# A change to a kernel

A Trainium2 kernel in raw Bass for eight cores. Each change is traced through the code before it is run; then its result is given, and at the end why.

## The inputs

The reference program's inputs, by name, type and shape, before any split over the cores:

~~~text
L0_attn_hidden_states: float32 [8, 2048, 1024]
L0_attn_Wq: float32 [256, 1024]
L0_attn_Wk: float32 [256, 1024]
L0_attn_Wv: float32 [1024, 1024]
L0_attn_Wo: float32 [1024, 1024]
L0_attn_g_weight: float32 [64]
L0_ffn_W1: float32 [4096, 1024]
L0_ffn_b1: float32 [4096]
L0_ffn_W2: float32 [1024, 4096]
L0_ffn_b2: float32 [1024]
~~~

## The kernel

This version passes the check below. Parts that the changes do not touch are left out, as marked.

~~~python
import contextlib
import math
import numpy as np
import concourse.bass as bass
import concourse.mybir as mybir
from concourse.bass_utils import run_bass_kernel_spmd
F32 = mybir.dt.float32
BF16 = mybir.dt.bfloat16
AF = mybir.ActivationFunctionType
ALU = mybir.AluOpType
AX = mybir.AxisListType.X
T = 2048
D = 1024
E = 64
FF = 4096
NT = 16
KD = 8
NI = 32
NJ = 32
SC = 1.0 / math.sqrt(32.0)
BI = 4.0 / math.sqrt(32.0)
KB = 1024
SBUF_BASE = 16512
EMPTIED_BY = {"q": "D", "k": "D", "qk": "D", "qg": "A", "qv": "AD", "s": "A",
              "vk": "AD", "v": "A", "kx": "A", "q2": "A", "vv": "A", "v1": "A", "t": "A",
              "wo": "D", "th": "D"}
TH_SLOT = 26
def ln_tile(i):
    return {0: 5, 1: 6, 2: 8, 3: 9}.get(i, i + 7 if i <= 8 else None)
LN_LATE = {0: 4, 2: 7, 4: 10}
def turned_first(i):
    t = ln_tile(i - 1) if i else None
    return () if t is None else (t,)
def turned_late(i):
    return (LN_LATE[i],) if i in LN_LATE else ()
def own_unit(n):
    if 16 <= n < 28:
        return ("kx", n)
    return ("v", n) if n % 16 == 15 else ("vk", n)
# ... lines 40 to 53 left out
def side_value(B):
    return {2: 18, 3: 22, 5: 26}[B]
def value_unit(n):
    if not 16 <= n < 28:
        return own_unit(n)
    m, r = divmod(n - 16, 4)
    return (("vv", n), ("vv", n - 1), ("qv", (2, 3, 5)[m]), ("v1", n))[r]
def square_unit(B):
    return ("qv" if B in (2, 3, 5) else "qg", B)
N_FIRST = 17
N_SETUP = 26
# ... lines 65 to 83 left out
UNITS = unit_table()
UID = {u: n for n, u in enumerate(UNITS)}
A_DONE = []
D_DONE = []
# ... lines 88 to 90 left out
PAIR_NO = [(n - UID[("s", 31)]) % 2 for n in range(len(UNITS))]
# ... lines 92 to 95 left out
LAST_ON_PAIR = [max([m for m in range(n) if PAIR_NO[m] == PAIR_NO[n]], default=None)
                for n in range(len(UNITS))]
LOADS = [("a1", n) for n in range(16)] + [("t1", n) for n in range(12)]
# ... lines 99 to 101 left out
LID = {x: n for n, x in enumerate(LOADS)}
STG = [n % 2 for n in range(28)] + [None] * (len(LOADS) - 28)
# ... lines 104 to 107 left out
ORD = [STG[:n + 1].count(STG[n]) for n in range(len(LOADS))]
GP_Q = {3: 1, 6: 2, 10: 3, 14: 4, 18: 5, 22: 6, 26: 7}
GP_LOADS = {8: [0, 1], 25: [16], 26: [17], 30: [18]}
# ... lines 111 to 114 left out
T_PE = 4
# ... lines 116 to 118 left out
def updates(i):
    return i + 1 if i < 15 else i
NU = 16
NG = 2 * NU
PRODUCTS = ("P1", "P7", "P5", "P6", "P2", "P4", "P3")
def up_order():
    order = []
    for g in range(NG):
        for name in PRODUCTS:
            if name not in ("P7", "P4"):
                order.append((g, name))
            elif g >= 2:
                order.append((g - 1, name))
        if g == 0:
            order += [(0, "P7"), (0, "P4")]
    return order + [(NG - 1, "P7"), (NG - 1, "P4")]
UP_NO = {x: n + 1 for n, x in enumerate(up_order())}
DOWN_NO = {}
for _q in (0, 1):
    for _b in ("C11", "C12", "C21", "C22"):
        DOWN_NO[(_q, _b)] = len(DOWN_NO) + 1
for _q in range(2, 8):
    for _b in ("P1", "P5", "P6", "P2", "P7", "P3", "P4"):
        DOWN_NO[(_q, _b)] = len(DOWN_NO) + 1
OUT = []
# ... lines 144 to 149 left out
COPIED = [n for n in range(32) if n // 4 not in (1, 7)]
COPY_NO = {n: k + 1 for k, n in enumerate(COPIED)}
def out_no(q, name):
    return 4 * q + [x[0] for x in OUT[4 * q:4 * q + 4]].index(name)
LAST_OF = {"C11": "P2", "C22": "P7", "C12": "P3", "C21": "P4"}
ROW_SUM_AT = {21: "T1", 23: "T2", 25: "T4", 27: "T3"}
SIGN_AT = {22: 0, 24: 1, 26: 2, 28: 3, 29: 4, 30: 5, 31: 6}
def build_program():
    nc = bass.Bass("TRN2", target_bir_lowering=False)
    x_d = nc.dram_tensor("x", [T, D], F32, kind="ExternalInput").ap()
    wqk_d = nc.dram_tensor("wqk", [2, 128, KD, 256], F32, kind="ExternalInput").ap()
    wv_d = nc.dram_tensor("wv", [2, KD, 128, 512], F32, kind="ExternalInput").ap()
    wo_d = nc.dram_tensor("wo", [KD, 2, 128, 512], F32, kind="ExternalInput").ap()
    g_d = nc.dram_tensor("g128", [128, 1], F32, kind="ExternalInput").ap()
    w1_d = nc.dram_tensor("w1r", [16, 4, 128, 512], F32, kind="ExternalInput").ap()
    b1_d = nc.dram_tensor("b1r", [128, 32], F32, kind="ExternalInput").ap()
    w2_d = nc.dram_tensor("w2r", [16, 4, 128, 512], F32, kind="ExternalInput").ap()
    b2_d = nc.dram_tensor("b2r", [1, D], F32, kind="ExternalInput").ap()
    out_d = nc.dram_tensor("out", [T, D], F32, kind="ExternalOutput").ap()
    h_scr = nc.dram_tensor("h_scr", [NJ, 128, 4, 256], BF16, kind="Internal").ap()
    def at(name, shape, dt, off_kb):
        return nc.alloc_sbuf_tensor_at(name, shape, dt,
                                       offset=SBUF_BASE + int(off_kb * KB))
# ... lines 173 to 178 left out
    tx = {("T1", 0): at("tx10", [128, 4, 4, 128], BF16, 60),
          ("T2", 0): at("tx20", [128, 4, 4, 128], BF16, 76),
          ("T4", 0): at("tx40", [128, 4, 4, 128], BF16, 200),
          ("T1", 1): at("tx11", [128, 4, 4, 128], BF16, 84),
          ("T2", 1): at("tx21", [128, 4, 4, 128], BF16, 88),
          ("T4", 1): at("tx41", [128, 4, 4, 128], BF16, 48)}
    hP = [at("hP0", [128, 4, 16, 2, 128], BF16, 148),
          at("hP1", [128, 4, 16, 2, 128], BF16, 116)]
    hst = at("hst", [128, 2, 1024], BF16, 80)
    s5 = at("s5", [128, 2, 512], F32, 180)
    u2 = at("u2", [128, 2, 512], F32, 184)
    stg2 = [at(f"sta{n}", [128, 2048], F32, kb) for n, kb in enumerate((100, 108, 188))]
    w2r_at = (188, 192, 196, 72, 100, 104, 108, 112, 76, 84, 88, 92, 96, 64, 68, 80)
    wr = [at(f"wr{u}", [128, 4, 512], BF16, kb) for u, kb in enumerate(w2r_at)]
    tw = {"T1": at("tw1", [128, 16, 512], BF16, 0),
          "T2": at("tw2", [128, 16, 512], BF16, 16),
          "T4": at("tw4", [128, 16, 512], BF16, 48)}
    hS = {"S1": at("hS1", [128, 16, 128], BF16, 200),
          "S2": at("hS2", [128, 16, 128], BF16, 184),
          "S4": at("hS4", [128, 16, 128], BF16, 32)}
    ds5 = at("ds5", [128, 512], F32, 180)
    du2 = at("du2", [128, 512], F32, 182)
    ob = at("ob", [128, 4, 512], F32, 36)
    ld = [at(f"ld{n}", [128, 512], F32, kb) for n, kb in enumerate((205.5, 44, 46))]
    rst = at("rst", [128, 3, D], F32, 64)
    wqk = at("wqk_sb", [128, 2, KD, 256], BF16, 76)
    wv = at("wv_sb", [128, 2, KD, 512], BF16, 84)
    xr = at("xr", [128, 4, D], F32, 60)
    xn_tm = at("xn_tm", [128, 2, D], BF16, 200)
    ident = at("ident", [128, 128], BF16, 196.25)
    hio = at("hio", [128, 8], F32, 48.25)
    htmp = at("htmp", [128, 8], F32, 48.5)
    hmask = at("hmask", [128, 8], F32, 48.75)
    wo = at("wo_sb", [128, KD, D], BF16, 100)
    yT = at("yT", [128, NT, KD, 128], BF16, 116)
    qblk = at("qblk", [128, 2, 8, 512], BF16, 148)
    qkT = at("qkT", [128, 2, 2, 512], BF16, 164)
    vk = at("vk", [128, 2, 1024], BF16, 168)
    v2 = at("v2", [128, 12, 512], BF16, 48)
    kf0 = at("kf0", [128, 2, 8, 8, 16], BF16, 172)
# ... lines 219 to 228 left out
    KX = at("KX", [128, 8, 64], BF16, 196.5)
# ... lines 230 to 236 left out
    C_G, C_EPS, C_BI, C_Z, C_O, C_J = 0, 1, 2, 3, 4, 12
# ... lines 238 to 240 left out
    C_ST = 80
    C_MV = 104
    C_SD = 108
    C_RC = 110
    C_SS = 112
    C_SR = 128
    C_RI = 144
    C_ONES = 256
    def cc(col, n=1):
        return consts[:, col:col + n]
    nc.const_aps.register(F32, 0.0, cc(C_Z))
    nc.const_aps.register(F32, 1.0, cc(C_O))
    pSS = nc.alloc_psum_tensor("pSS", [128, 1024], F32)
    pST = nc.alloc_psum_tensor("pST", [128, 1024], F32)
    pY = nc.alloc_psum_tensor("pY", [128, 1024], F32)
    pW = nc.alloc_psum_tensor("pW", [128, 1024], F32)
    def set_of(g):
        return (pSS, pST) if g == 0 or g % 2 else (pW, pY)
    def set_before(g):
        return {0: None, 1: 0, 2: None}.get(g, g - 2)
    def up_bank(g, name):
        v, w = set_of(g)
        return {"C11": v[:, 0:512], "C12": v[:, 512:1024],
                "C21": w[:, 0:512], "C22": w[:, 512:1024]}[name]
    def down_bank(q, name):
        v, w = (pSS, pST) if q % 2 else (pW, pY)
        return {"C11": v[:, 0:512], "C12": v[:, 512:1024],
                "C21": w[:, 0:512], "C22": w[:, 512:1024]}[name]
    def h_part(q, u, par, half):
        return hP[u // 8][:, q % 4, 2 * (u % 8) + par, half, :]
    def h_parts(q, jh, par, half):
        return hP[jh][:, q % 4, par:16:2, half, :]
    def bank(key, half=0):
        t = (pSS, pW, pY)[PAIR_NO[UID[key]]]
        return t[:, 512 * half:512 * half + 512]
    def banks(key):
        return (pSS, pW, pY)[PAIR_NO[UID[key]]][:]
    ctx = contextlib.ExitStack()
    def S(name):
        return ctx.enter_context(nc.semaphore(name))
    class Ring:
        def __init__(self, name, k):
            self.s = [S(f"{name}{n}") for n in range(k)]
        def inc(self, dma, i):
            dma.then_inc(self.s[i % len(self.s)], 16)
        def wait_done(self, e, i):
            e.wait_ge(*ring_done(self, i))
    dC = S("dC"); dB2 = S("dB2"); dX = Ring("dX", 4); dA2 = Ring("dA2", 3)
    dQK = [S("dQK0"), S("dQK1")]; dV0 = [S("dV0a"), S("dV0b")]; dV1 = [S("dV1a"), S("dV1b")]; dWO = S("dWO")
    dQS = S("dQS"); dQP = S("dQP"); dQR = S("dQR"); dLD = Ring("dLD", 3)
    dRS = Ring("dRS", 3); dO = Ring("dO", 4);
    dL = [S(f"dL{n}") for n in range(6)]
    sIO = S("sIO"); gMK = S("gMK"); sMS = S("sMS"); sSU = S("sSU")
    sLB = S("sLB"); sLA = S("sLA"); sLS = S("sLS"); sLR = S("sLR"); sXN = S("sXN")
    pWU = S("pWU"); pYD = S("pYD"); pU = S("pU")
    pYT = S("pYT"); pTH = S("pTH"); pT = S("pT"); pP = S("pP"); pD = S("pD"); pDU = S("pDU")
    aT = S("aT"); aYT = S("aYT"); aW = S("aW"); aYS = S("aYS"); aRS = S("aRS"); aS0 = S("aS0")
    sA1 = S("sA1"); sA1D = S("sA1D"); sA2 = [S("sA2a"), S("sA2d")]; sSG = S("sSG"); sRW = S("sRW"); aG = S("aG")
    aSD = S("aSD"); aS5 = S("aS5"); aU2 = S("aU2")
    aDS = S("aDS"); aE = S("aE"); aD5 = S("aD5"); aDU = S("aDU")
    dQM = S("dQM"); dW = S("dW"); dKF = S("dKF"); dRD = S("dRD"); dRC = S("dRC")
    dNM = S("dNM"); dS1 = S("dS1"); sTR = S("sTR"); sTH = S("sTH"); sTC = S("sTC")
    sT1 = S("sT1"); sT2 = S("sT2"); sTA = S("sTA")
    dRB = S("dRB");  dOE = S("dOE"); dRU = S("dRU")
    dC12 = S("dC12"); dC22 = S("dC22"); sTS = S("sTS")
    sWA = S("sWA"); sWS = S("sWS"); sTW = S("sTW"); sTWA = S("sTWA"); sHA = S("sHA")
    sH = {"S1": S("sH1"), "S2": S("sH2"), "S3": S("sH3"), "S4": S("sH4")}
    dHS = [S("dHS0"), S("dHS1")]; dHL = Ring("dHL", 16)
    class Waits:
        def __init__(self, e):
            self.e = e
            self.met = {}
        def unmet(self, pairs):
            return [(s, v) for s, v in pairs if self.met.get(s.name, 0) < v]
        def wait_ge(self, s, v):
            if self.unmet([(s, v)]):
                self.e.wait_ge(s, v)
                self.met[s.name] = v
        def ahead(self, *pairs):
            left = self.unmet(pairs)
            for s, v in left[:-1]:
                self.wait_ge(s, v)
            return left[-1] if left else None
        def on(self, ins, pair):
            if pair is not None and self.unmet([pair]):
                ins._wait_ge(*pair)
                self.met[pair[0].name] = pair[1]
            return ins
    def loaded(key):
        n = LID[key]
        return dL[STG[n]], 16 * ORD[n]
    def filled(key):
        return pWU, UID[key] + 1
    def emptied(key):
        pairs = []
        if "A" in EMPTIED_BY[key[0]]:
            pairs.append((aW, A_DONE[UID[key]]))
        if "D" in EMPTIED_BY[key[0]]:
            pairs.append((dW, D_DONE[UID[key]]))
        return pairs
    def left_by(key):
        m = LAST_ON_PAIR[UID[key]]
        return [] if m is None else emptied(UNITS[m])
    def turned_pair(t):
        return (aT, t + 1) if t < T_PE else emptied(("t", t))[0]
    def ring_done(ring, i):
        return ring.s[i % len(ring.s)], 16 * (i // len(ring.s) + 1)
    def made(g, name):
        return pP, UP_NO[(g, name)]
    def down_made(q, name):
        return pD, DOWN_NO[(q, name)]
    def unit_filled(e, key):
        e.wait_ge(*filled(key))
    def unit_emptied(e, key):
        for s, v in emptied(key):
            e.wait_ge(s, v)
    def q_ready(e, B):
        unit_emptied(e, ("qk" if B else "q", B))
    TURN = (pW, pSS, pST, pY)
    def product(e, g, name):
        e.wait_ge(pP, UP_NO[(g, name)])
    def down_product(e, q, name):
        e.wait_ge(pD, DOWN_NO[(q, name)])
    def evicted(e, q, name):
        e.wait_ge(dOE, out_no(q, name) + 1)
    def bank_left(e, q, name):
        n = out_no(q, name)
        if n in COPY_NO:
            e.wait_ge(aE, COPY_NO[n])
        else:
            e.wait_ge(dOE, n + 1)
    def turned(e, t):
        if t < T_PE:
            e.wait_ge(aT, t + 1)
        else:
            unit_emptied(e, ("t", t))
    Q_SHARE = 4
    def values(n):
        return v2[:, n - 16, :] if 16 <= n < 28 else vk[:, n % 2, 0:512]
    def q_block(e, B, heads, done):
        q_ready(e, B)
        for h in heads:
            e.dma_start(out=qblk[16 * h:16 * h + 16, B % 2, h, :],
                        in_=qkT[16 * h:16 * h + 16, B % 2, 0, :]).then_inc(done, 16)
    def sync_stream(e):
        def x_in(t):
            dX.inc(e.dma_start(out=xr[:, t % 4, :],
                               in_=x_d[t * 128:(t + 1) * 128, :]), t)
        def x_next(t):
            e.wait_ge(sXN, t + 1)
            if t == 0:
                e.wait_ge(dQK[0], 16)
            elif t <= 2:
                e.wait_ge(dV0[t - 1], 16)
            if t + 4 < NT:
                x_in(t + 4)
# ... lines 397 to 400 left out
        def q_raw(B):
            q_ready(e, B)
            for g in range(2):
                e.dma_start(out=qf1[64:128, B % 2, g, :],
                            in_=qkT[64 * g:64 * g + 64, B % 2, 0, :]).then_inc(dQR, 16)
        def res_out(c):
            unit_emptied(e, ("wo", 16 + c))
            dRS.inc(e.dma_start(out=out_d[c * 128:(c + 1) * 128, :],
                                in_=rst[:, c % 3, :]), c)
        for t in range(3):
# ... lines 411 to 415 left out
        for i in range(NI):
            if i and i in LN_LATE:
                x_next(LN_LATE[i])
            if ln_tile(i) is not None:
                x_next(ln_tile(i))
            if side_unit(i) is not None and side_unit(i)[0] == "qk":
                q_block(e, i // 4 + 1, range(8 - Q_SHARE), dQS)
                q_raw(i // 4 + 1)
# ... lines 424 to 427 left out
        def a2_in(n):
            if n >= 3:
                e.wait_ge(sA2[(n - 3) % 2], (n - 3) // 2 + 1)
            else:
                unit_filled(e, ("wo", 31))
            dA2.inc(e.dma_start(
                out=stg2[n % 3][:].rearrange("p (m f) -> p m f", m=4, f=512),
                in_=w2_d[n].rearrange("m p f -> p m f")), n)
        for n in range(16):
            a2_in(n)
        def row_in(n):
            name, t, dh = OUT[n]
            if n in (1, 2):
                e.wait_ge(sT2, 16)
            if n >= 3:
                e.wait_ge(dOE, n - 2)
            dLD.inc(e.dma_start(out=ld[n % 3][:],
                                in_=x_d[t * 128:(t + 1) * 128,
                                        dh * 512:(dh + 1) * 512]), n)
        unit_emptied(e, ("wo", 31))
        for n in range(32):
            row_in(n)
        for n in range(28, 32):
            dO.wait_done(e, n)
    def gp_stream(e):
        e.iota(tio[:].rearrange("p a b -> p (a b)"), [[1, 128]], base=0,
               channel_multiplier=-1,
               allow_small_or_imprecise_dtypes=True).then_inc(sIO, 1)
        e.iota(hio[:], [[-16, 8]], base=0, channel_multiplier=1,
               allow_small_or_imprecise_dtypes=True).then_inc(sIO, 1)
        e.iota(mio[:, 0, :], [[-8, 4]], base=0, channel_multiplier=1,
               allow_small_or_imprecise_dtypes=True).then_inc(sIO, 1)
        e.iota(mio[:, 1, :], [[-16, 4]], base=-64, channel_multiplier=1,
               allow_small_or_imprecise_dtypes=True).then_inc(sIO, 1)
        e.wait_ge(sSU, N_FIRST)
        e.memset(m1[:], 0.0).then_inc(sMS, 1)
        e.memset(kf1[:].rearrange("p a g t -> p (a g t)"), 1.0).then_inc(sMS, 1)
        e.memset(qf1[:].rearrange("p a g t -> p (a g t)"), 1.0).then_inc(sMS, 1)
        e.memset(qblk[:, 1, :, :].rearrange("p h t -> p (h t)").bitcast(F32),
                 0.0).then_inc(sMS, 1)
# ... lines 468 to 475 left out
        def wo_in(n):
            e.dma_start(
                out=wo[:, 2 * n:2 * n + 2, :].rearrange("p k (h f) -> p (k h) f",
                                                        h=2, f=512),
                in_=wo_d[2 * n:2 * n + 2].rearrange("k h p f -> p (k h) f")
            ).then_inc(dWO, 16)
        def load(n):
# ... lines 483 to 494 left out
            if kind == "t2" and u in (8, 9):
                product(e, NG - 1, "P4")
            src = w1_d[u] if kind in ("a1", "t1") else w2_d[u]
            e.dma_start(out=stg[STG[n]][:].rearrange("p (m f) -> p m f", m=4, f=512),
# ... lines 499 to 520 left out
        for par in range(2):
            e.wait_ge(dHS[par], 16 * NU)
        def h_back(q, part):
            down_product(e, q, "C22" if q < 2 else "P4")
            jh, j0 = part // 2, 8 * (part % 2)
            dHL.inc(e.dma_start(
                out=hP[jh][:, q, j0:j0 + 8, :, :].rearrange("p j h t -> p j (h t)"),
                in_=h_scr[16 * jh + j0:16 * jh + j0 + 8, :, q, :].rearrange(
                    "j p x -> p j x")), 4 * q + part)
        def final_out(n):
            name, t, dh = OUT[n]
            e.wait_ge(dOE, n + 1)
            dO.inc(e.dma_start(out=out_d[t * 128:(t + 1) * 128,
                                         dh * 512:(dh + 1) * 512],
                               in_=ob[:, n % 4, :], accum_op=ALU.add), n)
        for c in (13, 14, 15):
            dRS.wait_done(e, c)
        for n in range(32):
            final_out(n)
            if n in (7, 11, 15, 19):
                for part in range(4):
                    h_back(n // 4 - 1, part)
    def vec_stream(e):
        w = Waits(e)
        su = [0]
        def pub(ins):
            su[0] += 1
            ins.then_inc(sSU, 1)
        def fence():
            e.wait_ge(sSU, su[0])
        def ln_a(t):
            s6 = C_ST + 12 * (t % 2)
            w.on(e.bn_stats(cc(s6, 6), xr[:, t % 4, 0:512]),
                 ring_done(dX, t)).then_inc(sLB, 1)
            e.bn_stats(cc(s6 + 6, 6), xr[:, t % 4, 512:1024]).then_inc(sLB, 1)
            w.on(e.bn_aggr(cc(C_MV + 2 * (t % 2), 2), cc(s6, 12)),
                 (sLB, 2 * t + 2)).then_inc(sLA, 1)
        def ln_b(t):
            w.on(e.reciprocal(cc(C_RC + t % 2), cc(C_SD + t % 2)),
                 (sLS, t + 1)).then_inc(sLR, 1)
            free = []
            if t >= T_PE + 2:
                free = [filled(("t", t - 2))]
            elif t >= 2:
                free = [(pT, t - 1)]
            p = w.ahead(*free, (sLR, t + 1))
            w.on(e.tensor_scalar(xn_tm[:, t % 2, :], xr[:, t % 4, :],
                                 cc(C_MV + 2 * (t % 2)), cc(C_RC + t % 2),
                                 ALU.subtract, ALU.mult), p).then_inc(sXN, 1)
# ... lines 570 to 582 left out
        pub(e.scalar_tensor_tensor(hmask[:], hio[:], 15.0, htmp[:], ALU.is_le,
                                   ALU.mult))
        pub(e.tensor_reduce(Bh[:], Ix[:, :, 0:16], AX, ALU.add))
        pub(e.tensor_copy(L0[:, :, 0, :], Ix[:, :, 0:16]))
        ixw = Ix[:, :, 1:17]
# ... lines 588 to 629 left out
        def empty_first(kind, half):
            w.on(e.tensor_copy(qkT[:, 0, half, :], bank((kind, 0))),
                 filled((kind, 0))).then_inc(dW, 1)
        def empty_qk(B):
            w.on(e.tensor_copy(qkT[:, B % 2, :, :].rearrange("p a t -> p (a t)"),
                               banks(("qk", B))), filled(("qk", B))).then_inc(dW, 1)
        def empty_kx(n):
            key = own_unit(n)
            if key[0] == "vk":
                w.on(e.tensor_copy(vk[:, n % 2, 512:1024], bank(key, 1)),
                     filled(key)).then_inc(dW, 1)
        def empty_v(B):
            w.on(e.tensor_copy(values(side_value(B)), bank(("qv", B), 1)),
                 filled(("qv", B))).then_inc(dW, 1)
# ... lines 644 to 672 left out
        def rms_and_scale(i):
            b = i % 2
            ri = cc(C_RI + 8 * b, 8)
            w.on(e.reciprocal(ri, cc(C_SR + 8 * b, 8)), (aRS, i + 1)).then_inc(dRC, 1)
            turned_out = [(pYT, i - 1)] if i >= 2 else []
            p = w.ahead(*turned_out, (dRC, i + 1))
            w.on(e.tensor_tensor(
                ytm[:, b, :].rearrange("p (h f) -> p h f", h=8, f=E),
                pY[:, 512 * b:512 * b + 512].rearrange("p (h f) -> p h f", h=8, f=E),
                ri.unsqueeze(2).broadcast_to([128, 8, E]), ALU.mult), p).then_inc(dNM, 1)
        def square_sums(i):
            b = i % 2
            w.on(e.tensor_reduce(cc(C_SS + 8 * b, 8),
                                 ysq[:].rearrange("p (h f) -> p h f", h=8, f=E),
                                 AX, ALU.add), (aYS, i + 1)).then_inc(dRD, 1)
        def empty_wo(i):
            c = i - 16
            sent = [ring_done(dRS, c - 3)] if c >= 3 else [(dB2, 16)]
            p = w.ahead(*sent, filled(("wo", i)))
            w.on(e.tensor_tensor(rst[:, c % 3, :], banks(("wo", i)), b2bc[:],
                                 ALU.add), p).then_inc(dW, 1)
        def abs_sum(key, col):
            w.on(e.tensor_reduce(cc(col), stg[STG[LID[key]]][:], AX, ALU.add,
                                 apply_absolute_value=True), loaded(key)).then_inc(sA1D, 1)
        def sum_part(i):
            if i in A1_SLOT and A1_SLOT.index(i) in A1_DVE:
                n = A1_SLOT.index(i)
                abs_sum(("a1", n), C_A1 + n)
        def abs_sum2(n):
            w.on(e.tensor_reduce(cc(C_A2 + n), stg2[n % 3][:], AX, ALU.add,
                                 apply_absolute_value=True),
                 ring_done(dA2, n)).then_inc(sA2[1], 1)
        def threshold(src, n, col):
            e.tensor_scalar(cc(C_TH), src, 1.0 / (FF * D), 1e-8, ALU.mult,
                            ALU.max).then_inc(sTH, 1)
            e.wait_ge(sTH, n + 1)
            e.tensor_scalar(cc(col), cc(C_TH), 0.5, None, ALU.mult).then_inc(sTC, 1)
            e.tensor_scalar(cc(col + 1), cc(C_TH), -0.5, None,
                            ALU.mult).then_inc(sTC, 1)
            e.wait_ge(sTC, 2 * n + 2)
        tern = [0]
        def ternary(dst, key, col, done, part=slice(0, 2048)):
            src = stg[STG[LID[key]]][:, part]
            dst = dst[:, part]
            w.on(e.tensor_single_scalar(dst, src, cc(col + 1), ALU.is_lt),
                 loaded(key)).then_inc(sTA, 1)
            tern[0] += 1
            last = w.on(e.scalar_tensor_tensor(dst, src, cc(col), dst, ALU.is_gt,
                                               ALU.subtract), (sTA, tern[0]))
            if part.stop == 2048:
                last.then_inc(done, 1)
        def ternary1(u, part=slice(0, 2048)):
            if u == 1:
                unit_filled(w, own_unit(31))
            if u == 2:
                for c in (13, 14, 15):
                    dRS.wait_done(w, c)
            if u >= 3:
                product(w, 2 * (u - 3) + 1, "P4")
            ternary(w1c[u % 3][:, 0:4, :].rearrange("p m f -> p (m f)"),
                    ("t1", u), C_T1, sT1, part)
        def sums1(u):
            c = w1c[u % 3]
            w.on(e.tensor_tensor(c[:, 4, :], c[:, 2, :], c[:, 3, :], ALU.add),
                 (sT1, u + 1)).then_inc(sWA, 1)
            w.on(e.tensor_tensor(c[:, 5, :], c[:, 4, :], c[:, 0, :], ALU.subtract),
                 (sWA, 2 * u + 1)).then_inc(sWA, 1)
            e.tensor_tensor(c[:, 2, :], c[:, 0, :], c[:, 2, :], ALU.subtract)
            w.on(e.tensor_tensor(c[:, 6, :], c[:, 1, :], c[:, 5, :], ALU.subtract),
                 (sWA, 2 * u + 2)).then_inc(sWS, 1)
        def ternary2(u):
            p = w.ahead(loaded(("t2", u)), (sSG, u + 1))
            dst = wr[u][:].rearrange("p j f -> p (j f)")
            w.on(e.scalar_tensor_tensor(dst, stg[STG[LID[("t2", u)]]][:], cc(C_T2), dst,
                                        ALU.is_gt, ALU.min), p).then_inc(sT2, 1)
        def row_sum(name, p):
# ... lines 749 to 763 left out
            w.on(e.tensor_tensor(out, x, y, ALU.subtract),
                 (sTS, no) if no not in (0, 4) else None).then_inc(sTS, 1)
        def add12(g):
            p = w.ahead((aU2, g + 1), made(g, "P3"))
            b = up_bank(g, "C12")
            w.on(e.tensor_tensor(b, b, u2[:, g % 2, :], ALU.add), p).then_inc(dC12, 1)
        def add22(g):
            m = set_before(g)
            read = [(aG, 2 * m + 2)] if m is not None else []
            p = w.ahead(*read, (aS5, g + 1), made(g, "P7"))
            w.on(e.tensor_tensor(up_bank(g, "C22"), up_bank(g, "C21"), s5[:, g % 2, :],
                                 ALU.add), p).then_inc(dC22, 1)
        empty_first("q", 0)
        p, = emptied(("q", 0))
# ... lines 778 to 783 left out
        for i in range(NI):
            B = i // 4
# ... lines 786 to 828 left out
            if i == TH_SLOT - 1:
                e.wait_ge(sA1, len(A1_ACT))
                e.wait_ge(sA1D, len(A1_DVE))
                e.tensor_reduce(cc(C_S1), cc(C_A1, 16), AX, ALU.add).then_inc(sTR, 1)
            if i == TH_SLOT:
                unit_filled(w, ("th", 0))
# ... lines 835 to 851 left out
        for g in range(2, NG):
# ... lines 853 to 864 left out
            if g == 20:
                e.wait_ge(sA2[0], 8)
                e.wait_ge(sA2[1], 8)
                e.tensor_reduce(cc(C_S2), cc(C_A2, 16), AX, ALU.add).then_inc(sTR, 1)
            if g == 21:
                e.wait_ge(pTH, 1)
# ... lines 871 to 891 left out
        def own_sum(ins):
            hs[0] += 1
            ins.then_inc(sHA, 1)
        def sums_h(q, name):
            if q >= 4:
                for part in range(4):
                    dHL.wait_done(e, 4 * (q - 4) + part)
            if q > 2:
                down_product(e, q - 1, {"S1": "P5", "S2": "P6", "S4": "P3",
                                        "S3": "P6"}[name])
            e.wait_ge(sHA, hs[0])
            for jh in range(2):
                a11, a12 = (h_parts(q, jh, par, 0) for par in range(2))
                a21, a22 = (h_parts(q, jh, par, 1) for par in range(2))
                s1, s2, s4 = (hS[k][:, 8 * jh:8 * jh + 8, :] for k in ("S1", "S2", "S4"))
                if name == "S1":
                    ins = e.tensor_tensor(s1, a21, a22, ALU.add)
                elif name == "S2":
                    ins = e.tensor_tensor(s2, s1, a11, ALU.subtract)
                elif name == "S3":
                    ins = e.tensor_tensor(a21, a11, a21, ALU.subtract)
                else:
                    ins = e.tensor_tensor(s4, a12, s2, ALU.subtract)
                own_sum(ins)
            e.wait_ge(sHA, hs[0])
            e.sem_inc(sH[name], 1)
        done = 0
        for u in range(len(SIGN_AT), NU):
            ternary2(u)
            while done < 2 * (u - 7):
# ... lines 922 to 924 left out
        for name in ("S1", "S2", "S3", "S4"):
            sums_h(2, name)
        for u in range(NU):
            sums2(u, "T4")
        def out_part(n):
            q = n // 4
            name, t, dh = OUT[n]
            r = ob[:, n % 4, :]
            if n in COPY_NO:
                full = [(aE, COPY_NO[n])]
            else:
                full = [ring_done(dO, n - 4), down_made(q, name if q < 2 else LAST_OF[name])]
            src = r if n in COPY_NO else down_bank(
                q, "C21" if q >= 2 and name == "C22" else name)
            if q >= 2 and name in ("C22", "C12"):
                kept, done, no = ((ds5, aD5, 1) if name == "C22" else (du2, aDU, 2))
                p = w.ahead((done, q - 1), *full)
                w.on(e.tensor_tensor(r, src, kept[:], ALU.add), p).then_inc(dRU, 1)
                full = [(dRU, 2 * (q - 2) + no)]
                src = r
            p = w.ahead(ring_done(dLD, n), *full)
            w.on(e.tensor_tensor(r, src, ld[n % 3][:], ALU.add), p).then_inc(dOE, 1)
        for n in range(4):
            out_part(n)
            for u in range(4 * n, 4 * n + 4):
                sums2(u, "T3")
        for n in range(4, 8):
            out_part(n)
        for q in range(2, 8):
            more = q + 1 < 8
            if more:
                sums_h(q + 1, "S1")
                sums_h(q + 1, "S2")
                sums_h(q + 1, "S3")
            out_part(4 * q)
            out_part(4 * q + 1)
            out_part(4 * q + 2)
            if more:
                sums_h(q + 1, "S4")
            out_part(4 * q + 3)
    def sca_stream(e):
        w = Waits(e)
        w.wait_ge(sSU, 4)
        e.activation(cc(C_J), cc(C_Z), AF.Sqrt)
        def ln_sqrt(t):
            w.on(e.activation(cc(C_SD + t % 2), cc(C_MV + 2 * (t % 2) + 1), AF.Sqrt,
                              bias=cc(C_EPS)), (sLA, t + 1)).then_inc(sLS, 1)
        def empty_own(n):
            key = own_unit(n)
            if key[0] in ("vk", "v"):
                ins = e.copy(vk[:, n % 2, 0:512], bank(key))
            else:
                ins = e.copy(vk[:, n % 2, 512:1024], bank(key))
            w.on(ins, filled(key)).then_inc(aW, 1)
        def empty_turned(t):
            w.on(e.copy(xnT[:, t, :, :].rearrange("p k f -> p (k f)"),
                        banks(("t", t))), filled(("t", t))).then_inc(aW, 1)
        def features_q(n):
            w.on(e.activation(qf0[:, n % 2, :, :].rearrange("p h f -> p (h f)"),
                              banks(("q2", n)), AF.Square),
                 filled(("q2", n))).then_inc(aW, 1)
# ... lines 986 to 999 left out
        def rms_sqrt(i):
            w.on(e.activation(cc(C_SR + 8 * (i % 2), 8), cc(C_SS + 8 * (i % 2), 8),
                              AF.Sqrt, scale=1.0 / E, bias=cc(C_EPS)),
                 (dRD, i + 1)).then_inc(aRS, 1)
        def abs_sum(key, col, done):
            buf = stg[STG[LID[key]]][:]
            w.on(e.activation(buf, buf, AF.Abs, accum_out=cc(col)),
                 loaded(key)).then_inc(done, 1)
        def sum_part(i):
            if i in A1_SLOT and A1_SLOT.index(i) in A1_ACT:
                n = A1_SLOT.index(i)
                abs_sum(("a1", n), C_A1 + n, sA1)
        def empty_y(i):
            w.on(e.mul(yT[:, i % 16, 4 * (i // 16):4 * (i // 16) + 4, :].rearrange(
                           "p b t -> p (b t)"),
                       pY[:, 512 * (i % 2):512 * (i % 2) + 512], cc(C_G)),
                 (pYT, i + 1)).then_inc(aYT, 1)
        def turn_out(t):
            w.on(e.copy(xnT[:, t, :, :].rearrange("p k f -> p (k f)"),
                        TURN[t][:]), (pT, t + 1)).then_inc(aT, 1)
# ... lines 1020 to 1063 left out
        def seed(g):
            free = []
            if g == 2:
                free = emptied(("wo", 30))
            elif g:
                free = [(aG, 2 * set_before(g) + 2)]
            p = w.ahead(*free, made(g, "P1"))
            w.on(e.copy(up_bank(g, "C21"), up_bank(g, "C11")), p).then_inc(aSD, 1)
        def keep5(g):
            p = w.ahead(*([(dC22, g - 1)] if g >= 2 else []), made(g, "P5"))
            w.on(e.copy(s5[:, g % 2, :], up_bank(g, "C12")), p).then_inc(aS5, 1)
        def keep_u2(g):
            p = w.ahead(*([(dC12, g - 1)] if g >= 2 else []), made(g, "P6"))
            w.on(e.copy(u2[:, g % 2, :], up_bank(g, "C21")), p).then_inc(aU2, 1)
        def gelu(g, par):
            u, p = g // 2, g % 2
# ... lines 1080 to 1090 left out
        def abs_sum2(n):
            buf = stg2[n % 3][:]
            w.on(e.activation(buf, buf, AF.Abs, accum_out=cc(C_A2 + n)),
                 ring_done(dA2, n)).then_inc(sA2[0], 1)
        def sign2(u):
            if u == 0:
# ... lines 1097 to 1099 left out
            if u == 3:
                for c in (13, 14, 15):
                    dRS.wait_done(w, c)
            if u in (4, 5):
                w.wait_ge(sT2, 4)
# ... lines 1105 to 1108 left out
            if u == 15:
                for par in range(2):
                    w.wait_ge(dHS[par], 16 * NU)
            w.on(e.activation(wr[u][:].rearrange("p j f -> p (j f)"),
                              stg[STG[LID[("t2", u)]]][:], AF.Sign,
                              bias=cc(C_T2)), loaded(("t2", u))).then_inc(sSG, 1)
        def spill(g, par):
            if g % 2:
                e.wait_ge(aG, 2 * g + 1 + par)
                e.dma_start(out=h_scr[g - 1 + par].rearrange("p k x -> p (k x)"),
                            in_=hst[:, par, :]).then_inc(dHS[par], 16)
        def copy_out(n):
            q = n // 4
            name = OUT[n][0]
            p = w.ahead(ring_done(dO, n - 4) if n >= 4 else (sT2, 16),
                        down_made(q, name if q < 2 else LAST_OF[name]))
            src = "C21" if q >= 2 and name == "C22" else name
            w.on(e.copy(ob[:, n % 4, :], down_bank(q, src)), p).then_inc(aE, 1)
        seed(0)
        keep5(0)
# ... lines 1129 to 1157 left out
        for q in range(2, 8):
# ... lines 1159 to 1163 left out
            else:
                w.wait_ge(dC22, NG)
            w.on(e.copy(ds5[:], down_bank(q, "C12")), down_made(q, "P5")).then_inc(aD5, 1)
            if q > 2:
                evicted(w, q - 1, "C12")
            w.on(e.copy(du2[:], down_bank(q, "C21")), down_made(q, "P6")).then_inc(aDU, 1)
            for n in range(4 * q, 4 * q + 4):
                if q < 7:
                    copy_out(n)
    def ten_stream(e):
        w = Waits(e)
        def proj_q_or_k(dst, B, o, p=None):
            hf, t0 = B // 4, 4 * (B % 4)
            for kd in range(KD):
                mm = w.on(e.matmul(dst, wqk[:, hf, kd, o:o + 128],
                                   xnT[:, t0:t0 + 4, kd, :],
                                   start=(kd == 0), stop=(kd == KD - 1)), p)
            return mm
        def proj_v(dst, n, free=()):
            hf, c = n // 16, n % 16
            p = w.ahead(*((sem, 16) for sem in (dV0, dV1)[hf]), turned_pair(c), *free)
            for kd in range(KD):
                mm = w.on(e.matmul(dst, xnT[:, c, kd, :], wv[:, hf, kd, :],
                                   start=(kd == 0), stop=(kd == KD - 1)), p)
            return mm
# ... lines 1189 to 1201 left out
        def spread_q(n):
            key = ("q2", n)
            B, c4 = n // 4, n % 4
            p = w.ahead(*emptied(("qk" if B else "q", B)), *left_by(key))
            for h in range(8):
                mm = w.on(e.matmul(banks(key)[:, 128 * h:128 * h + 128],
                                   L0[:, h, :, :].rearrange("p o i -> p (o i)"),
                                   qkT[:, B % 2, 0, 128 * c4:128 * c4 + 128],
                                   start=True, stop=True), p)
            mm.then_inc(pWU, 1)
        def turn(dst, t, free=()):
            p = w.ahead((sXN, t + 1), *free)
            for kd in range(KD):
                mm = w.on(e.matmul(dst[:, 128 * kd:128 * kd + 128],
                                   xn_tm[:, t % 2, 128 * kd:128 * kd + 128], ident[:],
                                   start=True, stop=True), p)
            return mm
        def turn_y(i):
            for k in range(4):
                mm = w.on(e.matmul(pY[:, 512 * (i % 2) + 128 * k:512 * (i % 2) + 128 * k + 128],
                                   ytm[:, i % 2, 128 * k:128 * k + 128], ident[:],
                                   start=True, stop=True), (dNM, i + 1))
            mm.then_inc(pYT, 1)
        def turn_unit(t):
            turn(banks(("t", t)), t, left_by(("t", t))).then_inc(pWU, 1)
        def first(kind, o):
            p = w.ahead((dQK[0], 16), turned_pair(3))
            proj_q_or_k(bank((kind, 0)), 0, o, p).then_inc(pWU, 1)
# ... lines 1230 to 1287 left out
        def y_within(i):
            b = i % 2
            yb = pY[:, 512 * b:512 * b + 512]
            for h in range(8):
                mm = w.on(e.matmul(yb[:, E * h:E * h + E], Am[:, b, h, :],
                                   values(i)[:, E * h:E * h + E], start=False, stop=True,
                                   skip_group_check=True), (gMK, i + 1))
            mm.then_inc(pYD, 1)
# ... lines 1296 to 1309 left out
        def proj_out(i):
            key = ("wo", i)
            c = i - 16
            free = [] if i == 30 else left_by(key)
            p = w.ahead((dWO, 64), (aYT, 32 if i == 30 else i + 1), *free)
            for dh in range(2):
                for k in range(KD):
                    mm = w.on(e.matmul(bank(key, dh), yT[:, c, k, :],
                                       wo[:, k, 512 * dh:512 * dh + 512],
                                       start=(k == 0), stop=(k == KD - 1)), p)
            mm.then_inc(pWU, 1)
# ... lines 1321 to 1326 left out
        for i in range(NI):
# ... lines 1328 to 1358 left out
            if i == TH_SLOT:
                p = w.ahead(*left_by(("th", 0)), (sTR, 1))
                w.on(e.matmul(bank(("th", 0))[:, 0:1], consts[:, C_ONES:C_ONES + 128],
                              cc(C_S1), start=True, stop=True), p).then_inc(pWU, 1)
        def up(g, name):
            u, p = g // 2, g % 2
            m = set_before(g)
            waits = []
            if name == "P1":
                waits = [(sT1, u + 1)]
                if g == 0:
                    waits += emptied(("s", 31))
                elif g == 2:
                    waits += emptied(("wo", 31))
                else:
                    waits += [(aG, 2 * m + 1)]
            elif name == "P5":
                waits = [(sWS, u + 1)]
                if g < 2:
                    waits += [(sTS, 4 * g + 4)]
            elif name == "P4":
                waits = [(dC22, g + 1)]
            elif name == "P6":
                waits = [(aSD, g + 1)]
            elif name == "P3":
                waits = [(aS5, g + 1)]
            elif name == "P7":
                waits = [(aU2, g + 1)]
            elif name == "P2" and g == 21:
                w.wait_ge(aG, 2 * m + 2)
                w.wait_ge(sTR, 2)
                e.matmul(up_bank(g, "C22")[:, 0:1], consts[:, C_ONES:C_ONES + 128],
                         cc(C_S2), start=True, stop=True).then_inc(pTH, 1)
            dst = up_bank(g, {"P1": "C11", "P2": "C11", "P5": "C12", "P3": "C12",
                              "P6": "C21", "P7": "C21", "P4": "C21"}[name])
            blk = {"P1": 0, "P2": 1, "P3": 6, "P4": 3, "P5": 4, "P6": 5, "P7": 2}[name]
            a, b = slice(8 * p, 8 * p + 4), slice(8 * p + 4, 8 * p + 8)
            last = w.ahead(*waits)
            for kd in range(4):
                if name == "P1":
                    rows = xnT[:, a, kd, :]
                elif name == "P2":
                    rows = xnT[:, a, 4 + kd, :]
                elif name == "P3":
                    rows = xnT[:, b, 4 + kd, :]
                elif name == "P7":
                    rows = xnT[:, b, kd, :]
                else:
                    rows = tx[({"P5": "T1", "P6": "T2", "P4": "T4"}[name], p)][:, :, kd, :]
                mm = w.on(e.matmul(dst, w1c[u % 3][:, blk, 128 * kd:128 * kd + 128], rows,
                                   start=(kd == 0 and name in ("P1", "P5")),
                                   stop=(kd == 3), skip_group_check=True), last)
            mm.then_inc(pP, 1)
        for g in range(NG):
            for name in PRODUCTS:
                if name not in ("P7", "P4"):
                    up(g, name)
                elif g >= 2:
                    up(g - 1, name)
            if g == 0:
# ... lines 1419 to 1421 left out
                proj_out(30)
                up(0, "P4")
                proj_out(31)
        up(NG - 1, "P7")
        def plain(q, u):
            last = w.ahead((sT2, u + 1),
                           *([(aG, 2 * NG - 2 + 2 * q)] if u == 0 else []))
            for par in range(2):
                for half in range(2):
                    for dh in range(2):
                        name = (("C11", "C12"), ("C21", "C22"))[half][dh]
                        mm = w.on(e.matmul(down_bank(q, name), h_part(q, u, par, half),
                                           wr[u][:, 2 * par + dh, :],
                                           start=(u == 0 and par == 0),
                                           stop=(u == NU - 1 and par == 1),
                                           skip_group_check=True), last)
                        if u == NU - 1 and par == 1:
                            mm.then_inc(pD, 1)
            if q == 1 and u < NU - 1:
                mm.then_inc(pDU, 1)
        for blk in range(4):
            for q in range(2):
                for u in range(4 * blk, 4 * blk + 4):
                    plain(q, u)
                    if q == 0 and u == 0:
                        up(NG - 1, "P4")
        def down(q, name):
            if name == "P1":
                bank_left(w, q - 2, "C11")
                if q >= 4:
                    for part in range(4):
                        dHL.wait_done(w, 4 * (q - 4) + part)
            elif name == "P5":
                bank_left(w, q - 2, "C12")
                w.wait_ge(sH["S1"], q - 1)
            elif name == "P6":
                w.wait_ge(aDS, q - 1)
                w.wait_ge(sH["S2"], q - 1)
            elif name == "P7":
                w.wait_ge(aDU, q - 1)
                w.wait_ge(sH["S3"], q - 1)
            elif name == "P3":
                w.wait_ge(aD5, q - 1)
                w.wait_ge(sH["S4"], q - 1)
            elif name == "P4":
                bank_left(w, q, "C22")
            dst = down_bank(q, {"P1": "C11", "P2": "C11", "P5": "C12", "P3": "C12",
                                "P6": "C21", "P7": "C21", "P4": "C21"}[name])
            for u in range(NU):
                p = None
                if q == 2 and name in ("P6", "P7", "P4"):
                    p = (sTW, u + 1 + {"P6": 0, "P4": 16, "P7": 32}[name])
                elif q == 2 and name == "P5":
                    p = (sTWA, u + 1)
                cols = {"P1": wr[u][:, 0, :], "P2": wr[u][:, 2, :], "P3": wr[u][:, 3, :],
                        "P7": wr[u][:, 1, :], "P5": tw["T1"][:, u, :],
                        "P6": tw["T2"][:, u, :], "P4": tw["T4"][:, u, :]}[name]
                rows = {"P1": h_part(q, u, 0, 0), "P2": h_part(q, u, 1, 0),
                        "P4": h_part(q, u, 1, 1), "P7": h_part(q, u, 0, 1),
                        "P5": hS["S1"][:, u, :], "P6": hS["S2"][:, u, :],
                        "P3": hS["S4"][:, u, :]}[name]
                mm = w.on(e.matmul(dst, rows, cols,
                                   start=(u == 0 and name in ("P1", "P5")),
                                   stop=(u == NU - 1), skip_group_check=True), p)
            mm.then_inc(pD, 1)
        for q in range(2, 8):
            for name in ("P1", "P5", "P6", "P2", "P7", "P3", "P4"):
                down(q, name)
    with ctx:
        with nc.Block() as block:
            block.sync(sync_stream)
            block.tensor(ten_stream)
            block.vector(vec_stream)
            block.scalar(sca_stream)
            block.gpsimd(gp_stream)
    return nc
def kernel(L0_attn_hidden_states, L0_attn_Wq, L0_attn_Wk, L0_attn_Wv,
           L0_attn_Wo, L0_attn_g_weight, L0_ffn_W1, L0_ffn_b1, L0_ffn_W2,
           L0_ffn_b2):
    def f32(a):
        return np.asarray(a, dtype=np.float32)
    def packed(a):
        return np.ascontiguousarray(a)
# ... lines 1505 to 1510 left out
    g128 = packed(np.tile(f32(L0_attn_g_weight), 2).reshape(128, 1))
# ... lines 1512 to 1527 left out
~~~

## The check

Each version is built for the chip and then run in the instruction-level simulator with its race detector on. The run must end, and the outputs must be finite and agree with the reference within bounds. A version can fail by a data race, a semaphore race, a deadlock, NaN or inf, wrong values, a read of memory that it has not written, or a refusal by the build. The simulator fills memory that was never written with NaN and refuses most reads of bytes that still belong to an earlier tile. The race detector takes semaphore waits and drains, with what follows from them, as order. Queue order serves between TensorE's matmuls and transposes, except in the row-tile case below; on another engine it does not order a compute instruction's write after an earlier compute instruction's read, whatever the distance. It also counts as data races, when nothing orders them, two engines on one PSUM bank and 32-partition quadrant, reads included; two matmuls from different row tiles of one tiling mode into one bank and quadrant; and two Pool instructions in which different Q7 cores both read or both write the same 16 partitions, the cores being counted from each operand's start partition. A wait on an engine's compute instruction covers its earlier compute instructions. Most reads of SBUF or PSUM bytes last written under another tensor's name are refused, padding included.

## Change 1, to the kernel above

~~~diff
--- before.py
+++ after.py
@@ -200,6 +200,7 @@
     du2 = at("du2", [128, 512], F32, 182)
     ob = at("ob", [128, 4, 512], F32, 36)
     ld = [at(f"ld{n}", [128, 512], F32, kb) for n, kb in enumerate((205.5, 44, 46))]
+    la = at("la", [128, 512], F32, 148)
     rst = at("rst", [128, 3, D], F32, 64)
     wqk = at("wqk_sb", [128, 2, KD, 256], BF16, 76)
     wv = at("wv_sb", [128, 2, KD, 512], BF16, 84)
@@ -306,6 +307,7 @@
     sWA = S("sWA"); sWS = S("sWS"); sTW = S("sTW"); sTWA = S("sTWA"); sHA = S("sHA")
     sH = {"S1": S("sH1"), "S2": S("sH2"), "S3": S("sH3"), "S4": S("sH4")}
     dHS = [S("dHS0"), S("dHS1")]; dHL = Ring("dHL", 16)
+    dLA = S("dLA"); sLX = S("sLX"); dOL = S("dOL"); dOS = [S("dOS0"), S("dOS1")]
     class Waits:
         def __init__(self, e):
             self.e = e
@@ -375,6 +377,11 @@
         else:
             unit_emptied(e, ("t", t))
     Q_SHARE = 4
+    def last_block(cols):
+        name, t, dh = OUT[31]
+        return out_d[t * 128:(t + 1) * 128, dh * 512 + cols.start:dh * 512 + cols.stop]
+    def last_half(hf):
+        return down_bank(7, ("C11", "C12")[hf])[:, 0:256]
     def values(n):
         return v2[:, n - 16, :] if 16 <= n < 28 else vk[:, n % 2, 0:512]
     def q_block(e, B, heads, done):
@@ -447,8 +454,18 @@
         unit_emptied(e, ("wo", 31))
         for n in range(32):
             row_in(n)
-        for n in range(28, 32):
+            if n == 29:
+                dRS.wait_done(e, 15)
+                down_product(e, 4, "P4")
+                e.dma_start(out=la[:], in_=last_block(slice(0, 512))).then_inc(dLA, 16)
+        for hf in range(2):
+            cols = slice(256 * hf, 256 * hf + 256)
+            e.wait_ge(dOL, hf + 1)
+            e.dma_start(out=last_block(cols), in_=ob[:, 3, cols]).then_inc(dOS[hf], 16)
+        for n in range(28, 31):
             dO.wait_done(e, n)
+        for hf in range(2):
+            e.wait_ge(dOS[hf], 16)
     def gp_stream(e):
         e.iota(tio[:].rearrange("p a b -> p (a b)"), [[1, 128]], base=0,
                channel_multiplier=-1,
@@ -535,7 +552,7 @@
                                in_=ob[:, n % 4, :], accum_op=ALU.add), n)
         for c in (13, 14, 15):
             dRS.wait_done(e, c)
-        for n in range(32):
+        for n in range(31):
             final_out(n)
             if n in (7, 11, 15, 19):
                 for part in range(4):
@@ -958,10 +975,21 @@
                 sums_h(q + 1, "S3")
             out_part(4 * q)
             out_part(4 * q + 1)
+            if not more:
+                p = w.ahead((dLA, 16), ring_done(dLD, 31))
+                w.on(e.tensor_tensor(la[:], la[:], ld[31 % 3][:], ALU.add),
+                     p).then_inc(sLX, 1)
+                w.on(e.tensor_tensor(la[:], down_bank(7, "C21"), la[:], ALU.add),
+                     (sLX, 1)).then_inc(sLX, 1)
             out_part(4 * q + 2)
             if more:
                 sums_h(q + 1, "S4")
-            out_part(4 * q + 3)
+                out_part(4 * q + 3)
+        for hf in range(2):
+            cols = slice(256 * hf, 256 * hf + 256)
+            p = w.ahead(ring_done(dO, 27), (sLX, 2), (pD, DOWN_NO[(7, "P4")] + hf))
+            w.on(e.tensor_tensor(ob[:, 3, cols], last_half(hf), la[:, cols], ALU.add),
+                 p).then_inc(dOL, 1)
     def sca_stream(e):
         w = Waits(e)
         w.wait_ge(sSU, 4)
@@ -1445,6 +1473,15 @@
                     plain(q, u)
                     if q == 0 and u == 0:
                         up(NG - 1, "P4")
+        def last_product():
+            for hf in range(2):
+                bank_left(w, 7, ("C11", "C12")[hf])
+                for u in range(NU):
+                    mm = e.matmul(last_half(hf), h_part(7, u, 1, 1),
+                                  tw["T4"][:, u, 256 * hf:256 * hf + 256],
+                                  start=(u == 0), stop=(u == NU - 1),
+                                  skip_group_check=True)
+                mm.then_inc(pD, 1)
         def down(q, name):
             if name == "P1":
                 bank_left(w, q - 2, "C11")
@@ -1486,7 +1523,10 @@
             mm.then_inc(pD, 1)
         for q in range(2, 8):
             for name in ("P1", "P5", "P6", "P2", "P7", "P3", "P4"):
-                down(q, name)
+                if (q, name) == (7, "P4"):
+                    last_product()
+                else:
+                    down(q, name)
     with ctx:
         with nc.Block() as block:
             block.sync(sync_stream)
~~~

### Trace

1. Hunks in order.
 - `la`: new SBUF tensor, [128,512] F32 at 148 KB, 2 KB per partition, over part of `hP0`.
 - `dLA`, `sLX`, `dOL`, `dOS[0..1]`: five new semaphores.
 - `last_block`: column slices of the `out_d` block of `OUT[31]`. `last_half`: columns 0:256 of the C11 and C12 banks of q=7.
 - Sync: a load of `la` after `row_in(29)`, two half stores from `ob[:,3]`, and changed tail waits.
 - Pool: `final_out(31)` is gone.
 - Vector: `out_part(31)` is replaced by two adds into `la` and two half adds into `ob[:,3]`.
 - Tensor: `down(7,"P4")` becomes `last_product`, two 256-column groups.

2. Does `la` land on live bytes? `hP0` is [128,4,16,2,128] BF16 at 148 KB, so each q%4 slot takes 16*2*128*2 = 8192 bytes. `la` covers 148–150 KB: slot 0, j 0..3. Slot 0 serves q=0 and q=4; q=5,6,7 use slots 1..3. The load follows `down_product(e, 4, "P4")`, value 8+3*7 = 29, the last product of q=4, so all earlier matmuls on slot 0 are covered.

3. Vector also touches slot 0 for q=4: S1, S2 and S4 read it, S3 writes `a21`. Each `sums_h` waits on `sHA` before `e.sem_inc(sH[name], 1)`. The tensor queue waits `sH` at q-1 = 3 for S1, S2, S3 and S4 before P5, P6, P7 and P3 of q=4, all before that P4. The `h_back(0, part)` writes are covered by `dHL.wait_done` at P1 of q=4. The `la` DMA is therefore ordered after every old access.

4. Who writes `la` before its first read? The DMA fills all 512 columns under the name `la`. The first add waits `(dLA, 16)`. Nothing later writes those bytes under another name: `h_back` runs only for q 0..3, and h_back(0) is already awaited.

5. Is the DRAM read ordered after the residual stores? The tile index t of `OUT[31]` is in left-out lines, so `dRS.wait_done(e, 15)` (semaphore 0, value 96) might be the wrong one for t=13 or 14. But `sign2` at u==3 waits dRS for 13, 14 and 15, and `plain` waits `(sT2, u + 1)` up to 16, which follows `sSG`. pD at 29 comes after that. Ring entries 10, 11 and 12 were awaited by `empty_wo`, and earlier ones likewise. Every residual store precedes the load, whatever t is.

6. Accumulating DMAs on the same block: n=31 was the only one for that (t, dh), as `final_out` indexes `OUT[n]` and now stops at 30. The other 31 blocks should be distinct, since each output block is added to once. The half stores follow the DMA read through dLA, the vector adds and `dOL`. No DRAM overlap appears.

7. Ring positions. `ring_done(dLD, 31)` is semaphore 1, value 16*11 = 176, buffer `ld[1]`. `row_in(31)` waits dOE≥29, which is out 28, the previous user of `ld[1]`. Vector asks for it after out 29, so dOE is already at 30 in its stream. The load of `la` sits between `row_in(29)` (dOE≥27) and `row_in(30)` (dOE≥28); its pD 29 needs only q=4. No circular wait here.

8. PSUM values. For q=7, `(pSS, pST)`: C11 = pSS bank 0, C12 = pSS bank 1, C21 = pST bank 0. C21 gets the scalar seed, then P6 and P7; formerly P4 was accumulated on top with start false. Now `la` = residual + x, then + C21, then + P4 computed alone. The same h rows, `h_part(7,u,1,1)`, and the same `tw["T4"]` columns are used, 0:256 and 256:512. The sum equals the former accumulating store.

9. Is C21 complete when the second `la` add reads it? That add itself waits only `(sLX, 1)`. The order of names in `OUT` is left out, but `dRU` numbering puts C22 ahead of C12, and the consumers after P2, P7, P3, P4 fit C11, C22, C12, C21. Out 29 as C22 waits pD for P7 and reads C21, so the vector queue has already observed P7. The scalar copy into `du2` read C21 before P7, since P7 waits `aDU`. No tensor instruction writes pST afterwards, as P3 and both new groups go to pSS. No bank pair remains open.

10. Are the reused banks free? `bank_left(w, 7, "C11")`: q=7 is not in `COPIED`, so it waits dOE≥29, out 28's completion, after its read of C11. For hf=1 it waits the dOE of C12, 31 in the order of step 9. Out 30 reads C12 in its first add, whose completion the second awaits by `dRU`. The scalar copy of C12 into `ds5` precedes P3 by `aD5`; its C11 read precedes P6 by `aDS`.

11. Accumulation. Each group has `start=(u == 0)`, separate banks. The Trainium skill's PSUM page says first_mm clears the has_written bits of the whole bank on the written quadrants; nothing else there is still needed, so the group overwrites at u=0 and accumulates through u=15. Vector reading half 0 in bank 0 while tensor fills bank 1 is a different-bank pair.

12. Counts on pD: plain gives 8, q=2..6 give 35 (43), six products of q=7 give 49, then 50 and 51. The waits are DOWN_NO[(7,"P4")] + hf = 50 and 51. They match. No later waiter uses a shifted number.

13. `ob[:,3]`: the previous user is n=27. `ring_done(dO, 27)` is semaphore 3, value 112, reached by final_out(27); no n=31 increment follows on it. That DMA waited dOE≥28, so vector's and scalar's older accesses are also ordered. Each half store waits `dOL` 1 or 2, both increments from the one vector queue.

14. Vector hazards: first `la` add to second by `(sLX, 1)`, second to the halves by `(sLX, 2)`. Each add has at most one PSUM operand, and all operands start at partition 0, as the Trainium skill's VectorE page asks for two SBUF inputs.

15. Deadlock walk at the end: tensor hf=0 needs out 28; hf=1 needs out 30. Vector reaches out 30 after the `la` adds, which need only sync loads and P7. Out 30 needs P3, issued before `last_product`. The half adds then get 50 and 51. Sync's tail needs `dOL`, dO 28..30 and `dOS`. All satisfiable. Pool's `final_out(30)` needs dOE 31, which occurs.

16. Weighing. The riskiest access is the `la` DMA over hP0 slot 0, closed by `down_product(e, 4, "P4")`; the next is the reuse of C11 and C12, closed by `bank_left`. The only residual doubt is the left-out order in `OUT`, which printed consumers support. The forecast is that the version passes.

Verdict before the run: it passes the check (chance of passing: 91 in 100).

### Result

The version passed the check. It also gave the right result on a Trainium2 chip.

## Why change 1 passed

A near version failed with a data race:

~~~text
PsumBankConflict: PSUM bank conflict (core 0): DVE READ(pST) and the earlier PE WRITE(pST) both use PSUM bank 2, partitions 0-31, and nothing orders them: the earlier instruction is PE instruction #3968 and engine DVE is only synchronized with PE instructions through #3952.
Prior Instruction I-4499 :  PE Matmult out=[dt.float32@pST_set+256:[[1024, 128], [1, 256]]] in=[dt.bfloat16@tw4_87_set+7936:[[8192, 128], [1, 256]], dt.bfloat16@hP1_62_set+16256:[[16384, 128], [1, 128]]] start_tensor_calc=False stop_tensor_calc=True tile_size=(128, 128) tile_position=(0, 0)  update:S[pD]++1
[cut]
~~~

From that version to this one:

~~~diff
--- before.py
+++ after.py
@@ -381,4 +381,6 @@
         name, t, dh = OUT[31]
         return out_d[t * 128:(t + 1) * 128, dh * 512 + cols.start:dh * 512 + cols.stop]
+    def last_half(hf):
+        return down_bank(7, ("C11", "C12")[hf])[:, 0:256]
     def values(n):
         return v2[:, n - 16, :] if 16 <= n < 28 else vk[:, n % 2, 0:512]
@@ -976,5 +978,8 @@
             if not more:
                 p = w.ahead((dLA, 16), ring_done(dLD, 31))
-                w.on(e.tensor_tensor(la[:], la[:], ld[1][:], ALU.add), p).then_inc(sLX, 1)
+                w.on(e.tensor_tensor(la[:], la[:], ld[31 % 3][:], ALU.add),
+                     p).then_inc(sLX, 1)
+                w.on(e.tensor_tensor(la[:], down_bank(7, "C21"), la[:], ALU.add),
+                     (sLX, 1)).then_inc(sLX, 1)
             out_part(4 * q + 2)
             if more:
@@ -983,7 +988,7 @@
         for hf in range(2):
             cols = slice(256 * hf, 256 * hf + 256)
-            p = w.ahead(ring_done(dO, 27), (sLX, 1), (pD, DOWN_NO[(7, "P4")] + hf))
-            w.on(e.tensor_tensor(ob[:, 3, cols], down_bank(7, "C21")[:, cols],
-                                 la[:, cols], ALU.add), p).then_inc(dOL, 1)
+            p = w.ahead(ring_done(dO, 27), (sLX, 2), (pD, DOWN_NO[(7, "P4")] + hf))
+            w.on(e.tensor_tensor(ob[:, 3, cols], last_half(hf), la[:, cols], ALU.add),
+                 p).then_inc(dOL, 1)
     def sca_stream(e):
         w = Waits(e)
@@ -1470,11 +1475,11 @@
                         up(NG - 1, "P4")
         def last_product():
-            bank_left(w, 7, "C22")
             for hf in range(2):
-                out = slice(256 * hf, 256 * hf + 256)
+                bank_left(w, 7, ("C11", "C12")[hf])
                 for u in range(NU):
-                    mm = e.matmul(down_bank(7, "C21")[:, out], h_part(7, u, 1, 1),
-                                  tw["T4"][:, u, out], start=False,
-                                  stop=(u == NU - 1), skip_group_check=True)
+                    mm = e.matmul(last_half(hf), h_part(7, u, 1, 1),
+                                  tw["T4"][:, u, 256 * hf:256 * hf + 256],
+                                  start=(u == 0), stop=(u == NU - 1),
+                                  skip_group_check=True)
                 mm.then_inc(pD, 1)
         def down(q, name):
~~~

The tightest place is the overlap in `last_product`. Vector adds half 0 at pD ≥ 50, `(pD, DOWN_NO[(7, "P4")] + hf)`, while TensorE still runs the 16 matmuls of half 1. `down_bank(7, ("C11", "C12")[hf])[:, 0:256]` puts the halves in the two banks of pSS, so read and write never share a bank. `bank_left(w, 7, ("C11", "C12")[hf])` orders each bank's reuse after its old reader. C21 (pST) is read earlier, after P7, its last writer: the wait for C22 names P7 and comes first on Vector's queue.

The near version kept both halves in C21, at columns 0:256 and 256:512. Its message shows the write at `pST_set+256` in PE #3968, with `update:S[pD]++1`: half 1's last matmul. Vector was ordered only through #3952, 16 (`NU`) instructions earlier, so half 0's last. The reader is likely the half-0 add, which waited only for pD 50. Disjoint columns do not help. The deciding rule, in the message and on the skill's PSUM page, is that two engines may not touch one bank and quadrant unordered. The near version on a chip: not run.

The trace in hindsight. The forecast was right. Step 11 decided it: "Vector reading half 0 in bank 0 while tensor fills bank 1 is a different-bank pair". Step 16 ranked the `la` load as the riskiest access, although the near version's failure lay in the bank split. Step 9 rested on the left-out order in `OUT`. Correct values need `OUT[31]` to be C21, and the `dRU` numbers put C22 before C12, so C22 is output 28 or 29 and its wait for P7 precedes the second `la` add. Step 6 guessed that the other 31 blocks are distinct; the pass shows no race there. The correct chip run settles the result itself.

To carry over. When a last product is split so that another engine drains one half while TensorE fills the other, check that the halves lie in different PSUM banks, since disjoint columns of one bank still collide, and that each borrowed bank's earlier readers are awaited.
